# A change to a kernel

A Trainium2 kernel in raw Bass. Each change is traced through the code before it is run; then its result is given, and at the end why.

## The inputs

From the reference program:

~~~python
kernel_name = 'mk_prb_d1_jaxref_r8_c9dc63'
_drawn_inputs = setup_inputs
def setup_inputs(seed: int=0):
    np.random.seed(seed)
    _w = jnp.asarray
    def _L0_attn_setup():
        import jax, jax.numpy as jnp
        import numpy as np
        HEADS = 16
        SCALE = 8.0
        EPS = 1e-12
        def _l2norm(t):
            n = jnp.sqrt(jnp.sum(t * t, axis=-1, keepdims=True))
            return t / jnp.maximum(n, EPS)
        key = jax.random.key(seed)
        k0, k1, k2, k3, k4 = jax.random.split(key, 5)
        b, n, d = (1, 512, 128)
        w_scale = 1.0 / np.sqrt(d)
        return {'x': jax.random.normal(k0, (b, n, d), dtype=jnp.float32), 'Wq': jax.random.normal(k1, (d, d), dtype=jnp.float32) * w_scale, 'Wk': jax.random.normal(k2, (d, d), dtype=jnp.float32) * w_scale, 'Wv': jax.random.normal(k3, (d, d), dtype=jnp.float32) * w_scale, 'Wo': jax.random.normal(k4, (d, d), dtype=jnp.float32) * w_scale}
    _L0_attn_in = _L0_attn_setup()
    def _L0_ffn_setup():
        import jax, jax.numpy as jnp
        import numpy as np
        B, S, H, M, E, K = (4, 256, 128, 512, 8, 2)
        key = jax.random.key(seed)
        ks = jax.random.split(key, 6)
        x = jax.random.normal(ks[0], (B, S, H), dtype=jnp.float32)
        Wr = jax.random.normal(ks[1], (E, H), dtype=jnp.float32) * (1.0 / np.sqrt(H))
        W1 = jax.random.normal(ks[2], (E, M, H), dtype=jnp.float32) * np.sqrt(2.0 / (H + M))
        b1 = jax.random.normal(ks[3], (E, M), dtype=jnp.float32) * 1e-06
        W2 = jax.random.normal(ks[4], (E, H, M), dtype=jnp.float32) * np.sqrt(2.0 / (H + M))
        b2 = jax.random.normal(ks[5], (E, H), dtype=jnp.float32) * 1e-06
        return {'x': x, 'Wr': Wr, 'W1': W1, 'b1': b1, 'W2': W2, 'b2': b2}
    _L0_ffn_in = _L0_ffn_setup()
    _d = {'L0_attn_x': _L0_attn_in['x'], 'L0_attn_Wq': _L0_attn_in['Wq'], 'L0_attn_Wk': _L0_attn_in['Wk'], 'L0_attn_Wv': _L0_attn_in['Wv'], 'L0_attn_Wo': _L0_attn_in['Wo'], 'L0_ffn_Wr': _L0_ffn_in['Wr'], 'L0_ffn_W1': _L0_ffn_in['W1'], 'L0_ffn_b1': _L0_ffn_in['b1'], 'L0_ffn_W2': _L0_ffn_in['W2'], 'L0_ffn_b2': _L0_ffn_in['b2']}
    _x0 = _d['L0_attn_x']
    _d['L0_attn_x'] = jax.random.normal(jax.random.fold_in(jax.random.key(seed), 1), (16, 512, 128), dtype=_x0.dtype)
    del _x0
    return _d
def setup_inputs(seed=0):
    import zlib
    import numpy as np
    out = dict(_drawn_inputs(seed))
    spreads = {}
    factors = {}
    for name, (base, spread) in spreads.items():
        noise = np.random.default_rng([zlib.crc32(name.encode()), seed]).standard_normal(out[name].shape)
        drawn = base * np.exp(spread * noise) if base else spread * noise
        out[name] = jnp.asarray(drawn.astype(out[name].dtype))
    for name, factor in factors.items():
        out[name] = (out[name] * factor).astype(out[name].dtype)
    return out
~~~

## The kernel

This version passes the check below. Parts that the changes do not touch are left out, as marked.

~~~python
from contextlib import ExitStack
import concourse.bass as bass
from concourse import mybir
P = 128
ALU = mybir.AluOpType
ACT = mybir.ActivationFunctionType
AX = mybir.AxisListType
F32 = mybir.dt.float32
F16 = mybir.dt.float16
I32 = mybir.dt.int32
U16 = mybir.dt.uint16
def build(nc, x, Wq, Wk, Wv, Wo, Wr, W1, b1, W2_, b2, out):
    NB, N, D = x.shape
    E, M, _ = W1.shape
    H, DH = 16, D // 16
    TB = N // P
    T = NB * TB
    QH, NQ = 4, H // 4
    MC = M // P
    HP = P // 2
    TOPK = 2
    FJ = 2
    FT = FJ * P
    FSH = FT.bit_length() - 1
    FFN_TILES = (TOPK * NB * N + E * (FT - 1)) // FT
    SLOTS = FFN_TILES * FT
    HALF = NB // 2
# ... lines 28 to 30 left out
    BACK0 = RETURN0 + 4
    MOVES = TB * TOPK
    MORE = MOVES + 1
    SENT = MOVES + MORE * (HALF - 1)
    LEAD = 4
# ... lines 36 to 45 stand in the diff
    SELECT = 11
    UN, UW = 12, 3 * N
    KEPT = [0, 1, 2, 3, 4, 5, 6, 2, 3, 4, 5, 6]
    TILE_AT = (0, 3, 1, 2)
# ... lines 50 to 59 stand in the diff
        return [WHERE[name][0] for name in names]
# ... lines 61 to 75 stand in the diff
    with ExitStack() as ctx:
        def sb(name, shape, dt=F32):
            return ctx.enter_context(nc.sbuf_tensor(name, shape, dt))
        def sem(name):
            return ctx.enter_context(nc.semaphore(name))
        def sems(names):
            return [sem(n) for n in names.split()]
        def pair(name):
            return [sem(f"{name}{s}") for s in range(2)]
        def dram(name, shape, dt=F32):
            return nc.dram_tensor(name, shape, dt).ap()
# ... lines 87 to 89 left out
        slot_y = dram("slot_y", [SLOTS, D])
        chunks = slot_x.rearrange("(c r) d -> c (r d)", r=CHUNK)
        identf = sb("identf", [P, P])
# ... lines 93 to 99 stand in the diff
        wall = sb("wall", [P, WEND])
        wo = sb("wo", [P, D])
        wexp = sb("wexp", [P, E, WX])
        b1n = sb("b1n", [E * MC, P])
        acc = sb("acc", [P, T, D])
# ... lines 105 to 116 left out
        xts = sb("xts", [P, 2, 2, N])
        logits = sb("logits", [P, T, E])
        norms = sb("norms", [P, T, NQK])
        vp = xts[:].rearrange("p a s n -> p (a s n)")[:, 0:2 * TB * H // 2 * VW].rearrange("p (a m x) -> p a m x", a=2, x=VW)
        totals = xs[:, 0, 0].rearrange("p t d -> p (t d)").bitcast(F16)[:, 0:T * E].rearrange("p (c n) -> p c n", n=P)
        prob = sb("prob", [P, max(KEPT) + 1, UW])
# ... lines 123 to 125 left out
        sq = flat_prob[:, 2 * M:2 * M + 4 * TB * 2 * D].rearrange("p (a s t c) -> p a s t c", a=2, s=2, t=TB)
        split = flat_prob[:, 12 * N:12 * N + 2 * TB * D].bitcast(U16)\
# ... lines 128 to 148 left out
        pick = sb("pick", [P, P], F16)
# ... lines 150 to 156 stand in the diff
        qks = sb("qks", [P, 2, 2, NQ, N], F16)
        v = sb("v", [P, 2, TB * H, VW])
        rs = sb("rs", [P, N // 32, 2])
# ... lines 160 to 181 left out
        psum = ctx.enter_context(nc.psum_tensor("psum", [P, 8, 512], F32))
        flat_psum = psum[:].rearrange("p a n -> p (a n)")
# ... lines 184 to 186 left out
        ps_pick = psum[:, 7, 0:FFN_TILES]
        made = sem("made")
        w_in, wv_in, acc_in, b1_in, b2_in, wn_in = sems("w_in wv_in acc_in b1_in b2_in wn_in")
# ... lines 190 to 195 left out
        wtr_done, wt_ready, btr_done, bt_ready = sems("wtr_done wt_ready btr_done bt_ready")
        r_step, counted, totals_read, placed = sems("r_step counted totals_read placed")
        routed = sem("routed")
        residue_ready, later_ready = sems("residue_ready later_ready")
        gap_exp, = sems("gap_exp")
        pick_ready, picked, plan_ready = sems("pick_ready picked plan_ready")
# ... lines 202 to 208 stand in the diff
        rows_in, moved, xg_in, y_out = pair("rows_in"), pair("moved"), pair("xg_in"), pair("y_out")
        xgt_ready, w1_ready, w2_ready, hid_done = sems("xgt_ready w1_ready w2_ready hid_done")
        gelu_done, y_done, ys_ready = sems("gelu_done y_done ys_ready")
        block = ctx.enter_context(nc.Block())
        def some(count):
            return not isinstance(count, int) or count > 0
        def counted_by(eng, count):
            return count if isinstance(count, int) else eng.to_reg(count)
        def known(i, value):
            return isinstance(i, int) and i == value
        def at(i, n=1):
            return slice(i, i + n) if isinstance(i, int) else bass.ds(i, n)
# ... lines 221 to 224 left out
        def batch_cols(b):
            return xn_cols.rearrange("b d n -> d b n")[:, at(b), :].rearrange("d b n -> d (b n)")
# ... lines 227 to 261 left out
        def _(sp):
# ... lines 263 to 274 left out
            def store(i, par):
# ... lines 276 to 278 left out
                for s in range(2):
                    sp.wait_ge(xts_ready, 2 * i + s + 1)
                    sp.dma_start(batch_cols(2 * i + s), xts[:, par, s]).then_inc(cols_out[par][s], 16)
            def step(i, par, j):
                if not known(i, 0):
                    store(i - 1, 1 - par)
                load_weights(i)
# ... lines 286 to 308 stand in the diff
            sp.dma_start(b1n[:], b1.rearrange("e (c m) -> (e c) m", m=P)).then_inc(b1_in, 16)
            b2_all = b2.rearrange("e d -> (e d)").rearrange("(a e d) -> a e d", a=1, e=E).broadcast_to([P, E, D])
# ... lines 311 to 364 left out
            def body(b, par, second=False, last=False):
                if not last:
                    for t in range(TB):
                        if not second:
# ... lines 369 to 377 stand in the diff
                    if not known(b, HALF):
                        count = counted_by(sp, MOVES * (b - 1))
                        sp.wait_ge(made, 1)
                        sp.wait_ge(combined, count)
# ... lines 382 to 415 left out
            for h in range(2):
                sp.wait_ge(added, NB + h)
                first = TB * (NB - 1) + TB // 2 * h
                half = batch_rows(out, NB - 1)[:, TB // 2 * h:TB // 2 * (h + 1), :]
                sp.dma_start(half, acc[:, first:first + TB // 2, :]).then_inc(stored, 16)
            sp.wait_ge(stored, 16 * (NB + 1))
        @block.gpsimd
        def _(pool):
# ... lines 424 to 430 stand in the diff
            pool.iota(chunk_i[:], pattern=[[-P // E, E]], base=-P // E, channel_multiplier=1)
# ... lines 432 to 434 left out
            pool.memset(ones[:], 1.0).then_inc(made, 1)
            pool.wait_ge(made, 1)
            for m in (identf, identh):
                pool.affine_select(out=m[:], in_=m[:], compare_op=ALU.is_equal, fill=0.0, base=0,
# ... lines 439 to 445 stand in the diff
            pool.tensor_copy(my_chunk[:], chunk_i[:])
# ... lines 447 to 449 left out
            pool.memset(weight[:, 2 * E - 1:2 * E], 1.0 - E)
# ... lines 451 to 457 stand in the diff
            pool.memset(cnt[:], 0.0).then_inc(made, 1)
# ... lines 459 to 461 left out
            for c in range(T * E // P):
                same = residue[:].rearrange("p (a e) -> p a e", a=1).broadcast_to([P, T, E])
                ins = pool.affine_select(out=later[:, c], in_=same, compare_op=ALU.is_gt, fill=0.0, base=-P * c,
                                         pattern=[[E, T], [1, E]], channel_multiplier=-1)
            ins.then_inc(later_ready, 1)
            def sum_squares(i, par):
                if not (known(i, NB // 2 - 2) or known(i, NB // 2 - 1)):
                    count = counted_by(pool, 2 * i + 6)
# ... lines 470 to 531 left out
            def exps_done(count):
                count = counted_by(pool, count)
# ... lines 534 to 551 stand in the diff
            def send(b, k):
                if k in SENDS:
                    piece = MOVES + MORE * (b - 1) + SENDS.index(k)
# ... lines 555 to 618 left out
        def _(act):
# ... lines 620 to 623 left out
            def part_rows(i, s):
# ... lines 625 to 627 left out
                act.copy(split[:, s], whole[:, s]).then_inc(split_done, 1)
            def squares(i, par, s):
                for t in range(TB):
                    tile = TB * (2 * i + s) + t
# ... lines 632 to 638 stand in the diff
                for s in range(2):
                    act.wait_ge(ss_ready, 2 * i + s + 1)
                    act.activation(norms[:, at(TB * (2 * i + s), TB), :], sums[:, s], ACT.Sqrt, scale=1.0 / UP ** 2)\
# ... lines 642 to 694 left out
        def _(pe):
            pe.wait_ge(made, 2)
            def joint(i, par):
                for s in range(2):
                    pe.wait_ge(xts_ready, 2 * i + s + 1)
                    for t in range(TB):
# ... lines 701 to 707 stand in the diff
                    pe.wait_ge(xn_ready, 2 * i + s + 1)
                    if some(2 * i + s - 1):
                        pe.wait_ge(xts_ready, 2 * i + s - 1)
                    for t in range(TB):
# ... lines 712 to 718 stand in the diff
                if some(2 * i):
# ... lines 720 to 723 left out
                for c in range(MC):
                    mm = pe.transpose(psum[:, 7, c * P:(c + 1) * P], w2n[:, c * P:(c + 1) * P], identf[:])
                mm.then_inc(wtr_done, 1)
            stage_a(pe, step)
# ... lines 728 to 734 stand in the diff
                    if i == 0 and some(b - 2):
# ... lines 736 to 743 stand in the diff
                ap = ap[:, first:first + cols]
                return ap.rearrange("p (a c) -> p a c", c=HP)[:, ::-1, :] if kt == 2 else ap
            def scores(b, par, k):
# ... lines 747 to 750 left out
                if some(n - 1):
# ... lines 752 to 773 stand in the diff
            def weigh(b, par, c):
                chunk = CHUNKS[c]
                o = int(chunk[0])
                if c == 0:
                    pe.wait_ge(proj_evac, TB * (b + 1))
                    if known(b, 0):
                        pe.wait_ge(routed, 1)
# ... lines 781 to 787 stand in the diff
                            u, j = WHERE[f"p{g}"]
# ... lines 789 to 795 stand in the diff
                    for i in range(2):
                        kt, col, first, cols = FULL[int(chunk[2])][i]
                        for g in range(QH):
                            u, j = WHERE[f"{chunk}{g}"]
                            odd = (DH + 1) * (chunk[1] == "B")
# ... lines 801 to 807 stand in the diff
                pe.wait_ge(ot_ready, b + 1)
                pe.wait_ge(proj_evac, projected)
                for t in range(TB):
                    mm = pe.matmul(ps_out[:, t * D:(t + 1) * D], ot[:, t * P:(t + 1) * P], wo[:],
                                   start=True, stop=True)
                mm.then_inc(outp_done, 1)
# ... lines 814 to 844 left out
            pe.wait_ge(proj_evac, TB)
            def body(b, par, second=False, last=False):
                if known(b, HALF):
                    pe.wait_ge(gelu_done, MC * FFN_TILES)
                    pe.wait_ge(ys_ready, FFN_TILES)
# ... lines 850 to 885 stand in the diff
# ... lines 886 to 908 left out
# ... lines 909 to 915 stand in the diff
                pe.wait_ge(ot_ready, NB + h)
                for t in range(TB // 2 * h, TB // 2 * (h + 1)):
                    mm = pe.matmul(ps_last[h][:, t * D:(t + 1) * D], ot[:, t * P:(t + 1) * P], wo[:],
# ... lines 919 to 921 left out
        def _(dve):
# ... lines 923 to 1008 left out
            def next_step():
# ... lines 1010 to 1048 stand in the diff
                if some(b):
                    dve.wait_ge(qk_turned[t], 16 * b)
                whole_qk = qn[:].rearrange("p (s h) d -> p s h d", s=2)
                dve.tensor_copy(dup[:, t, :, :, 0:DH], whole_qk).then_inc(hi_done, 1)
                dve.wait_ge(hi_done, tile + 1)
                dve.tensor_tensor(dup[:, t, :, :, 3 * DH:4 * DH], whole_qk, dup[:, t, :, :, 0:DH], ALU.subtract)\
                    .then_inc(lo_done, 1)
                dve.wait_ge(lo_done, tile + 1)
                q_to = dup[:, t, 0].rearrange("p h (c d) -> p h c d", d=DH)
# ... lines 1058 to 1065 stand in the diff
                    dve.wait_ge(vp_made, 3)
# ... lines 1067 to 1077 stand in the diff
                select(T // ST - 1, c)
            dve.wait_ge(btr_done, 1)
            dve.tensor_copy(wexp[:, :, B1C:W2C], psum[:, 5, 0:E * MC].rearrange("p (e c) -> p e c", e=E))\
# ... lines 1081 to 1139 left out
            def pick_tiles():
                stepped(dve.tensor_scalar(past[:], ends[:].rearrange("p c e -> p (c e)"), tile_at[:], None, ALU.is_le))
                stepped(dve.tensor_tensor(past[:], past[:], weight[:], ALU.mult))
                stepped(dve.tensor_reduce(expert[:], past[:], AX.X, ALU.add))
                dve.tensor_scalar(pick[:], ones[:], expert[:], None, ALU.mult).then_inc(pick_ready, 1)
# ... lines 1145 to 1164 stand in the diff
                if some(b):
                    dve.wait_ge(ot_ready, b)
                dve.tensor_tensor(to_heads[:, half], of_heads,
                                  rs[:].rearrange("p j (x a) -> p j x a", a=1).broadcast_to([P, N // 32, 2, DH]),
                                  ALU.mult).then_inc(norm_done, 1)
            def turn_divided(b):
                dve.wait_ge(norm_done, 2 * b + 2)
                if some(b):
                    dve.wait_ge(outp_done, b)
                dve.transpose(ot, divided).then_inc(ot_ready, 1)
            def add_attention(b, combines):
                dve.wait_ge(outp_done, b + 1)
                if some(combines):
                    dve.wait_ge(combined, combines)
                if known(b, 0):
                    dve.wait_ge(acc_in, 16)
                a = acc[:, at(TB * b, TB), :]
                dve.tensor_tensor(a, ps_out.rearrange("p (t d) -> p t d", t=TB), a, ALU.add).then_inc(added, 1)
            def combine(m, j, part):
                for o in part:
                    c, t = o // TB, o % TB
                    if o == part[0]:
                        count = counted_by(dve, 8 * MOVES * (NB + m - j) + 16 * MOVES)
                        dve.wait_ge(made, 1)
                        dve.wait_ge(moved[j], count)
                    if c:
                        count = counted_by(dve, MOVES * m + o - TB + 1)
                        dve.wait_ge(made, 1)
                        dve.wait_ge(combined, count)
                    a = acc[:, at(TB * m + t), :]
                    r = rows[:, j, c, t:t + 1, :]
                    dve.scalar_tensor_tensor(out=a, in0=r, scalar=gate[:, c, at(TB * m + t)], in1=a,
                                             op0=ALU.mult, op1=ALU.add).then_inc(combined, 1)
            def body(b, par, second=False, last=False):
                fresh = known(b, 0) or known(b, HALF)
                def returned(first):
                    if second and not known(b, HALF):
# ... lines 1202 to 1241 stand in the diff
                        dve.wait_ge(hid_done, 2 * (k - 1))
                        dve.wait_ge(gelu_done, MC * (k - 1))
                    dve.tensor_copy(ws[:, s:s + 1, 0:W2C], wexp[:, at(e), 0:W2C]).then_inc(w1_ready, 1)
# ... lines 1245 to 1283 left out
                        copy_w2(k + 1, 1 - s, e)
# ... lines 1285 to 1290 stand in the diff
                        share_gates()
                with dve.Fori(2, BACK0 // 2) as i:
                    step(2 * i, 0)
                    step(2 * i + 1, 1)
                dve.wait_ge(added, HALF - 1)
                pieces = {}
                for m in range(HALF):
# ... lines 1298 to 1305 stand in the diff
                copy_y(FFN_TILES - 1, (FFN_TILES - 1) % 2)
# ... lines 1307 to 1342 left out
def kernel(**inputs):
# ... lines 1344 to 1348 left out
    for name in _INS:
        a = _np.ascontiguousarray(inputs[name])
        arrays[f"in_{name}"] = a
        args.append(nc.dram_tensor(f"in_{name}", a.shape, mybir.dt.from_np(a.dtype), kind="ExternalInput").ap())
    shape = arrays["in_L0_attn_x"].shape
    args.append(nc.dram_tensor("out_0", shape, F32, kind="ExternalOutput").ap())
# ... lines 1355 to 1357 left out
~~~

## The check

Each version is built for the chip and then run in the instruction-level simulator with its race detector on. The run must end, and the outputs must be finite and agree with the reference within bounds. A version can fail by a data race, a semaphore race, a deadlock, NaN or inf, wrong values, a read of memory that it has not written, or a refusal by the build. The simulator fills memory that was never written with NaN and refuses most reads of bytes that still belong to an earlier tile.

## Change 1, to the kernel above

~~~diff
--- before.py
+++ after.py
@@ -36,10 +36,7 @@
     SCALE, NORM_EPS, LN_EPS = 8.0, 1e-12, 1e-5
     UP = 64.0
     NQK = 2 * H
-    JC, WEND = E + 2 * D, E + 3 * D
-    KB = HP + E + D + HP
-    VB = KB + HP
-    NAT = N - WEND
+    WV0, WEND = E + 2 * D, E + 3 * D
     B1C, W2C, B2C = M, M + MC, 2 * M + MC
     WX = B2C + D
     ST = 4 * TB
@@ -50,10 +47,10 @@
     CHUNK = E * FT // P
     FULL = {1: [(0, HP, HP, N - HP), (3, 0, N - HP, HP)], 2: [(1, P + HP, P + HP, N - P - HP), (2, 0, 2 * P + HP, P + HP)]}
     MASK_AT = {1: 0, 2: P}
-    PIECES = ["p0 p1 0A10", "p2 p3 0A11", "0A12 0A13 0A20", "0A21 0A22 0A23", "0B10 0B11 0B12", "0B13 0B20 0B21",
-              "0B22 0B23 1A12", "1A13 1A10 1A11", "1A21 1A22 1A23", "1A20 1B10 1B11", "1B12 1B13 1B20", "1B21 1B22 1B23"]
+    PIECES = ["p0 p1 0A12", "p2 p3 0B12", "0A13 0B10 0A11", "0B13 0B11 0A10", "0B21 0A22 0B22", "0A23 0B20 0B23",
+              "0A21 0A20 1A12", "1B13 1B12 1B10", "1A11 1A10 1A13", "1B11 1A21 1A20", "1B21 1B22 1B20", "1A22 1B23 1A23"]
     WHERE = {piece: (u, j) for u, unit in enumerate(PIECES) for j, piece in enumerate(unit.split())}
-    CHUNKS = ["0A1", "0A2", "0B1", "0B2", "0p", "1p", "1A1", "1A2", "1B1", "1B2"]
+    CHUNKS = ["0p", "0A1", "0B1", "0B2", "0A2", "1p", "1A1", "1B1", "1B2", "1A2"]
     CN = len(CHUNKS)
     def units_of(chunk):
         names = [f"p{g}" for g in range(QH)] if chunk[1] == "p" else [f"{chunk}{g}" for g in range(QH)]
@@ -61,15 +58,14 @@
     LAST_USE = [max(c for c in range(CN) if u in units_of(CHUNKS[c])) for u in range(UN)]
     MASKS = []
     for unit in PIECES:
-        kinds = [piece[:3] if piece[0] != "p" else "" for piece in unit.split()]
-        MASKS.append([(kind, kinds.index(kind), kinds.count(kind)) for kind in dict.fromkeys(kinds) if kind])
+        kinds = [piece[2] if piece[0] != "p" else "" for piece in unit.split()]
+        MASKS.append([(int(kind), kinds.index(kind), kinds.count(kind)) for kind in dict.fromkeys(kinds) if kind])
     MASKED = [sum(len(m) for m in MASKS[:u + 1]) for u in range(UN)]
     MN = MASKED[-1]
-    KINDS = [kind[1] for masks in MASKS for kind, _, _ in masks]
     WV_PARTS = [(0, 0, QH), (QH * DH, 2 * QH, QH)]
     for o in range(2):
         for h in range(2):
-            WV_PARTS.append((VB + (QH * o + 2 * h) * DH, 2 * QH * o + QH + 2 * (1 - h), 2))
+            WV_PARTS.append(((2 * QH + QH * o + 2 * h) * DH, 2 * QH * o + QH + 2 * (1 - h), 2))
     def row_group(piece):
         return int(piece[3]) if piece[1] == "A" else int(piece[3]) ^ 2
     VW = 2 * DH + 2
@@ -93,7 +89,7 @@
         identh = sb("identh", [P, P], F16)
         before = sb("before", [P, P], F16)
         ones = sb("ones", [P, P], F16)
-        causal = sb("causal", [P, HP])
+        barred = sb("barred", [P, HP], F16)
         back = sb("back", [P, E])
         consti = sb("consti", [P, E + 1], I32)
         residue = sb("residue", [P, E], F16)
@@ -150,7 +146,7 @@
         slots = sb("slots", [P, T, TOPK], I32)
         gate = sb("gate", [P, TOPK, T])
         tile_i = sb("tile_i", [P, FFN_TILES], I32)
-        xt = sb("xt", [P, TB, P + HP])
+        xt = sb("xt", [P, N])
         rnb = sb("rnb", [P, TB, NQK])
         qn = sb("qn", [P, NQK, DH])
         dup = sb("dup", [P, TB, 2, H, 4 * DH], F16)
@@ -202,7 +198,7 @@
         xt_in, proj_done, rn_done, qn_done, proj_evac = sems("xt_in proj_done rn_done qn_done proj_evac")
         hi_done, dup_done = sems("hi_done dup_done")
         qk_turned = [sem(f"qk_turned{t}") for t in range(TB)]
-        scored, exp_done, masked, masked2, lo_done = sems("scored exp_done masked masked2 lo_done")
+        scored, exp_done, masked, lo_done = sems("scored exp_done masked lo_done")
         weighed, o_evac, wo_in, vp_made, vp_ready = sems("weighed o_evac wo_in vp_made vp_ready")
         rs_done, norm_done, ot_ready = sems("rs_done norm_done ot_ready")
         outp_done, added, idx_ready, combined, stored = sems("outp_done added idx_ready combined stored")
@@ -286,23 +282,18 @@
                 if not (known(i, NB // 2 - 2) or known(i, NB // 2 - 1)):
                     load_x(i + 2, par)
             load_x(0, 0)
-            sp.dma_start(wall[:, HP:HP + E], Wr.rearrange("e d -> d e"), allow_slow_non_contiguous=True).then_inc(w_in, 16)
-            sp.dma_start(wall[:, HP + E:HP + E + D], Wq).then_inc(w_in, 16)
-            slabs = Wk.rearrange("d (o s c) -> d s o c", s=2, c=QH * DH)
-            for side in range(2):
-                to = wall[:, KB + HP * (side - 1):KB + HP * side].rearrange("p (o c) -> p o c", o=2)
-                sp.dma_start(to, slabs[:, side]).then_inc(w_in, 16)
+            sp.dma_start(wall[:, 0:E], Wr.rearrange("e d -> d e"), allow_slow_non_contiguous=True).then_inc(w_in, 16)
+            sp.dma_start(wall[:, E:E + D], Wq).then_inc(w_in, 16)
+            sp.dma_start(wall[:, E + D:WV0], Wk).then_inc(w_in, 16)
             load_x(1, 1)
             for first, head, heads in WV_PARTS:
-                sp.dma_start(wall[:, first:first + heads * DH], Wv[:, head * DH:(head + heads) * DH])\
+                sp.dma_start(wall[:, WV0 + first:WV0 + first + heads * DH], Wv[:, head * DH:(head + heads) * DH])\
                     .then_inc(wv_in, 16)
             stage_a(sp, step)
             def load_xt(b):
                 if some(TB * b):
                     sp.wait_ge(proj_done, TB * b)
-                cols = batch_cols(b).rearrange("d (t c) -> d t c", t=TB)
-                sp.dma_start(xt[:, :, 0:P], cols).then_inc(xt_in, 16)
-                sp.dma_start(xt[:, :, P:P + HP], cols[:, :, 0:HP]).then_inc(xt_in, 16)
+                sp.dma_start(xt[:], batch_cols(b)).then_inc(xt_in, 16)
             sp.wait_ge(cols_out[0][0], 16 * (NB // 4))
             load_xt(0)
             store(NB // 2 - 1, 1)
@@ -369,9 +360,9 @@
                             rows_due(b, t)
                         if t == TB - 1 and known(b, HALF - 1):
                             first_tiles()
-                        elif t == TB - 1 and not known(b, NB - 2):
-                            load_xt(b + 2)
                         turn_qk(b + 1, t, 1 - par)
+                    if not (known(b, HALF - 1) or known(b, NB - 2)):
+                        load_xt(b + 2)
                 if not second:
                     rows_due(b, TB)
                 else:
@@ -424,7 +415,7 @@
             pool.memset(identf[:], 1.0)
             pool.memset(identh[:], 1.0)
             pool.memset(before[:], 1.0)
-            pool.memset(causal[:], 1.0)
+            pool.memset(barred[:], 0.0)
             pool.memset(v[:], 0.0)
             pool.iota(consti[:, 0:E], pattern=[[-1, E]], base=E, channel_multiplier=0)
             pool.iota(consti[:, E:], pattern=[[1, 1]], base=0, channel_multiplier=FT)
@@ -439,7 +430,7 @@
                                    pattern=[[-1, P]], channel_multiplier=1)
             pool.affine_select(out=before[:], in_=before[:], compare_op=ALU.is_gt, fill=0.0, base=0,
                                pattern=[[1, P]], channel_multiplier=-1)
-            pool.affine_select(out=causal[:], in_=causal[:], compare_op=ALU.is_ge, fill=0.0, base=HP,
+            pool.affine_select(out=barred[:], in_=barred[:], compare_op=ALU.is_ge, fill=-60000.0, base=HP,
                                pattern=[[1, HP]], channel_multiplier=-1).then_inc(made, 1)
             pool.affine_select(out=my_expert[:], in_=my_expert[:], compare_op=ALU.is_ge, fill=0.0, base=0,
                                pattern=[[-P // E, E]], channel_multiplier=1).then_inc(blank_made, 1)
@@ -451,7 +442,7 @@
             pool.memset(weight[:, 3 * E - 1:3 * E], 0.0)
             pool.memset(v[:, :, :, DH:DH + 1], 1.0)
             pool.wait_ge(blank_made, 1)
-            pool.affine_select(out=causal[0:HP, :], in_=causal[0:HP, :], compare_op=ALU.is_ge, fill=0.0, base=0,
+            pool.affine_select(out=barred[0:HP, :], in_=barred[0:HP, :], compare_op=ALU.is_ge, fill=-60000.0, base=0,
                                pattern=[[1, HP]], channel_multiplier=-1)
             pool.affine_select(out=my_expert[:], in_=my_expert[:], compare_op=ALU.is_gt, fill=0.0, base=P // E,
                                pattern=[[P // E, E]], channel_multiplier=-1)
@@ -534,18 +525,12 @@
                 pool.wait_ge(made, 1)
                 pool.wait_ge(exp_done, count)
             def mask(b, k):
-                for i, (kind, first, n) in enumerate(MASKS[k]):
-                    nth = MASKED[k] - len(MASKS[k]) + i
-                    if KINDS[nth] != KINDS[nth - 1] and not (nth == 0 and known(b, 0)):
-                        count = counted_by(pool, MN * b + nth)
-                        pool.wait_ge(made, 1)
-                        pool.wait_ge(masked, count)
+                for kind, first, n in MASKS[k]:
                     exps_done(UN * b + k + 1)
-                    spot = MASK_AT[int(kind[2])]
-                    parts, base = (P, HP) if kind[1] == "A" else (HP, 0)
-                    p = prob[0:parts, KEPT[k], first * N:(first + n) * N]
+                    spot = MASK_AT[kind]
+                    p = prob[:, KEPT[k], first * N:(first + n) * N]
                     p = p.rearrange("p (r c) -> p r c", r=n)[:, :, spot:spot + P]
-                    pool.affine_select(out=p, in_=p, compare_op=ALU.is_ge, fill=0.0, base=base,
+                    pool.affine_select(out=p, in_=p, compare_op=ALU.is_ge, fill=0.0, base=HP,
                                        pattern=[[0, n], [0, 2], [1, HP]], channel_multiplier=-1).then_inc(masked, 1)
             SENDS = (0, 1, 3, 4, 5, 6, 8, 9, 11)
             BACKS = (0, 1, 3, 4, 6, 7, 9, 10)
@@ -632,7 +617,7 @@
                     if t == 0 and some(2 * i + s - 3):
                         act.wait_ge(ss_ready, 2 * i + s - 3)
                     act.wait_ge(joint_done, tile + 1)
-                    act.activation(sq[:, par, s, t, :], psum[:, 2 + t, E:JC], ACT.Square)
+                    act.activation(sq[:, par, s, t, :], psum[:, 2 + t, E:WV0], ACT.Square)
                     act.copy(logits[:, at(tile), :], psum[:, 2 + t, 0:E].rearrange("p (a e) -> p a e", a=1))\
                         .then_inc(sq_ready, 1)
             def roots(i):
@@ -701,7 +686,7 @@
                         tile = TB * (2 * i + s) + t
                         if some(tile - TB + 1):
                             pe.wait_ge(sq_ready, tile - TB + 1)
-                        pe.matmul(psum[:, 2 + t, 0:JC], xts[:, par, s, t * P:(t + 1) * P], wall[:, HP:HP + JC],
+                        pe.matmul(psum[:, 2 + t, 0:WV0], xts[:, par, s, t * P:(t + 1) * P], wall[:, 0:WV0],
                                   start=True, stop=True).then_inc(joint_done, 1)
             def step(i, par, j):
                 for s in range(2):
@@ -712,7 +697,7 @@
                         mm = pe.transpose(psum[:, s, t * P:(t + 1) * P], xns[:, s, t, :], identf[:])
                     mm.then_inc(tr_done, 1)
                 if known(i, 1):
-                    pe.wait_ge(w_in, 64)
+                    pe.wait_ge(w_in, 48)
                 if not known(i, 0):
                     joint(i - 1, 1 - par)
                 pe.wait_ge(wn_in, 32 * (i + 1))
@@ -728,7 +713,7 @@
             def project(b, i):
                 t = tile_of(b, i)
                 if i == 0:
-                    pe.wait_ge(xt_in, 32 * (b + 1))
+                    pe.wait_ge(xt_in, 16 * (b + 1))
                 if not known(b, 0):
                     if i == 0 and known(b, 1):
                         pe.wait_ge(routed, 1)
@@ -736,8 +721,7 @@
                         pe.wait_ge(added, b - 2)
                     pe.wait_ge(proj_evac, TB * b + i)
                 bank = psum[:, t, :] if known(b, 0) else psum[:, 7, :]
-                pe.matmul(bank[:, NAT:NAT + KB], xt[:, t, 0:P], wall[:, 0:KB], start=True, stop=True)
-                pe.matmul(bank[:, NAT + KB:], xt[:, t, HP:HP + P], wall[:, KB:WEND], start=True, stop=True)\
+                pe.matmul(bank[:, 0:3 * D], xt[:, t * P:(t + 1) * P], wall[:, E:WEND], start=True, stop=True)\
                     .then_inc(proj_done, 1)
             pairs = [v[:, i].rearrange("p (m j) x -> p m (j x)", j=2) for i in range(2)]
             def queries(ap, kt, first, cols):
@@ -752,22 +736,25 @@
                     pe.wait_ge(exp_done, n - 1)
                 s = score[k % 2]
                 names = PIECES[k].split()
-                for c in range(2 * TB if names[0][0] == "p" else 0):
-                    o, kt = c // TB, c % TB
-                    for side in range(2):
-                        for j in range(2):
-                            g = 32 * (int(names[j][1]) ^ 2 * side)
-                            low = slice(kt * P, kt * P + HP)
-                            keys = slice(kt * P + HP * side, kt * P + HP * (side + 1))
-                            pe.matmul(s[HP * side:HP * (side + 1), j * N + c * HP:j * N + (c + 1) * HP],
-                                      qks[g:g + 32, par, 1, o + 2 * side, keys],
-                                      qks[g:g + 32, par, 0, 2 * o + side, low], start=True, stop=True)
+                if names[0][0] == "p":
+                    bias = barred[:].rearrange("p (a c) -> p a c", a=1).broadcast_to([P, 2 * TB, HP])
+                    for j in range(2):
+                        pe.matmul(s[:, j * N:(j + 1) * N], identh[:], bias, start=True, stop=False, skip_group_check=True)
+                    for c in range(2 * TB):
+                        o, kt = c // TB, c % TB
+                        low = slice(kt * P, kt * P + HP)
+                        for side in range(2):
+                            for j in range(2):
+                                g = 32 * (int(names[j][1]) ^ 2 * side)
+                                pe.matmul(s[HP * side:HP * (side + 1), j * N + c * HP:j * N + (c + 1) * HP],
+                                          qks[g:g + 32, par, 1, 2 * o + side, low], qks[g:g + 32, par, 0, 2 * o + side, low],
+                                          start=False, stop=True, skip_group_check=True)
                 full = [(j, name) for j, name in enumerate(names) if name[0] != "p"]
                 for i in range(2):
                     for j, name in sorted(full, key=lambda x: -int(x[1][2])):
                         kt, col, first, cols = FULL[int(name[2])][i]
                         g, slab = 32 * row_group(name), 2 * int(name[0]) + (name[1] == "B")
-                        keys = qks[g:g + 32, par, 1, int(name[0]) + 2 * (name[1] == "B"), kt * P:(kt + 1) * P]
+                        keys = qks[g:g + 32, par, 1, slab, kt * P:(kt + 1) * P]
                         mm = pe.matmul(s[:, j * N + col:j * N + col + cols], keys,
                                        queries(qks[g:g + 32, par, 0, slab], kt, first, cols), start=True, stop=True)
                 mm.then_inc(scored, 1)
@@ -781,7 +768,7 @@
                 if c in (0, 5) and some(2 * b + o):
                     pe.wait_ge(o_evac, 2 * b + o)
                 if chunk[1] == "p":
-                    pe.wait_ge(masked2, 2 * b + 2)
+                    pe.wait_ge(exp_done, UN * b + 2)
                     pe.wait_ge(vp_ready, b + 1)
                     for kt in range(TB):
                         for g in range(QH):
@@ -789,7 +776,7 @@
                             col = j * N + (TB * o + kt) * HP
                             mm = pe.matmul(ps_o[32 * g:32 * g + VW, kt * P:kt * P + HP],
                                            vp[:, par, kt * H // 2 + QH * o + g, :], prob[:, KEPT[u], col:col + HP],
-                                           start=(c == 5 and kt == 0), stop=(c == 4 and kt == TB - 1),
+                                           start=(kt == 0), stop=False,
                                            skip_group_check=True)
                 else:
                     pe.wait_ge(masked, MN * b + MASKED[max(units_of(chunk))])
@@ -801,7 +788,7 @@
                             mm = pe.matmul(queries(ps_o[32 * g:32 * g + VW], kt, first, cols),
                                            pairs[par][:, kt * H // 2 + QH * o + g, odd:odd + VW],
                                            prob[:, KEPT[u], j * N + col:j * N + col + cols],
-                                           start=(c == 0 and i == 0), stop=(c == CN - 1 and i == 1),
+                                           start=False, stop=(c in (4, CN - 1) and i == 1),
                                            skip_group_check=True)
                 mm.then_inc(weighed, 1)
             def out_project(b, projected):
@@ -850,36 +837,47 @@
                 fresh = known(b, 0) or known(b, HALF)
                 for k in range(UN):
                     scores(b, par, k)
-                    if k == 0 and not fresh:
-                        weigh(b - 1, 1 - par, 7)
+                    if k == 1 and not last and not known(b, 0):
+                        project(b + 1, 0)
+                    elif k == 2 and not fresh:
                         weigh(b - 1, 1 - par, 8)
-                    elif k == 2 and not fresh:
-                        weigh(b - 1, 1 - par, 9)
-                    elif k in (1, 3, 5, 7) and not last and not known(b, 0):
-                        project(b + 1, k // 2)
-                    elif k in (3, 5, 7) and known(b, 0):
-                        project(b + 1, k // 2 - 1)
-                    elif k in (4, 6, 8):
-                        weigh(b, par, k // 2 - 2)
+                    elif k == 3:
+                        if not fresh:
+                            weigh(b - 1, 1 - par, 9)
+                        if not last:
+                            project(b + 1, 0 if known(b, 0) else 1)
+                    elif k == 4:
+                        weigh(b, par, 0)
+                    elif k == 5:
+                        if not last:
+                            project(b + 1, 1 if known(b, 0) else 2)
+                        weigh(b, par, 1)
+                    elif k == 6:
+                        weigh(b, par, 2)
+                    elif k == 7:
+                        if not last:
+                            project(b + 1, 2 if known(b, 0) else 3)
+                        weigh(b, par, 3)
+                    elif k == 8 and known(b, 0):
+                        project(b + 1, 3)
+                    elif k == 8 and known(b, 1):
+                        pe.wait_ge(pick_ready, 1)
+                        pe.wait_ge(proj_evac, TB * (b + 2))
+                        pe.matmul(ps_pick, pick[:], identh[:, 0:FFN_TILES], start=True, stop=True).then_inc(picked, 1)
                     elif k == 9:
-                        weigh(b, par, 3)
                         weigh(b, par, 4)
-                        if known(b, 1):
-                            pe.wait_ge(pick_ready, 1)
-                            pe.wait_ge(proj_evac, TB * (b + 2))
-                            pe.matmul(ps_pick, pick[:], identh[:, 0:FFN_TILES], start=True, stop=True).then_inc(picked, 1)
-                    elif k == 10 and not known(b, 0):
                         if known(b, 1):
                             pe.wait_ge(wo_in, 16 * 4 * QH)
                             pe.wait_ge(plan_ready, 1)
-                        out_project(b - 1, TB * (b + 1) if last else TB * (b + 2))
-                    elif k == 11:
+                        if not known(b, 0):
+                            out_project(b - 1, TB * (b + 1) if last else TB * (b + 2))
+                    elif k == 10:
                         weigh(b, par, 5)
                         weigh(b, par, 6)
-                    if known(b, 0) and k == 8:
-                        project(b + 1, 3)
+                    elif k == 11:
+                        weigh(b, par, 7)
             def between():
-                for c in range(7, CN):
+                for c in range(8, CN):
                     weigh(HALF - 1, 1, c)
                 def hidden(k, s):
                     pe.wait_ge(xgt_ready, k + 1)
@@ -909,7 +907,7 @@
                 expert_tiles(pe, step)
                 outputs(FFN_TILES - 1, (FFN_TILES - 1) % 2)
             attention(pe, body, between)
-            for c in range(7, CN):
+            for c in range(8, CN):
                 weigh(NB - 1, 1, c)
             pe.wait_ge(added, NB - 1)
             for h in range(2):
@@ -1010,39 +1008,31 @@
                 nonlocal steps
                 steps += 1
                 return steps
-            def scale_of(b):
-                if some(TB * b):
+            def scale_of(b, to):
+                if some(TB * b) and not (isinstance(b, int) and b > HALF):
                     dve.wait_ge(qn_done, TB * b)
-                own = norms[:, at(TB * b, TB), 0:NQK - H // 2]
-                dve.tensor_scalar(rnb[:, :, 0:NQK - H // 2], own, NORM_EPS / UP, None, ALU.max)
-                for half in range(2):
-                    here, there = slice(HP * half, HP * (half + 1)), slice(HP * (1 - half), HP * (2 - half))
-                    ins = dve.tensor_scalar(rnb[here, :, NQK - H // 2:], norms[there, at(TB * b, TB), NQK - H // 2:],
-                                            NORM_EPS / UP, None, ALU.max)
-                ins\
-                    .then_inc(rn_done, 1)
+                dve.tensor_scalar(to, norms[:, at(TB * b, TB), :], NORM_EPS / UP, None, ALU.max).then_inc(rn_done, 1)
                 dve.wait_ge(rn_done, 2 * b + 1)
-                dve.reciprocal(rnb[:], rnb[:]).then_inc(rn_done, 1)
-            def unload(b, par, i):
+                dve.reciprocal(to, to).then_inc(rn_done, 1)
+            def unload(b, par, i, late=False):
                 tile, t = TB * b + i, tile_of(b, i)
                 if i == 0:
-                    dve.wait_ge(rn_done, 2 * b + 2)
+                    dve.wait_ge(rn_done, 2 * NB if late else 2 * b + 2)
                 dve.wait_ge(proj_done, tile + 1)
                 if some(tile):
                     dve.wait_ge(lo_done, tile)
                 bank = psum[:, t, :] if known(b, 0) else psum[:, 7, :]
-                scale = rnb[:, t, :].rearrange("p (h a) -> p h a", a=1).broadcast_to([P, NQK, DH])
-                dve.tensor_tensor(qn[:], bank[:, NAT + HP + E:NAT + VB].rearrange("p (h d) -> p h d", d=DH), scale, ALU.mult)\
+                scale = norms[:, at(TB * b + t), :].rearrange("p t (h a) -> p (t h) a", a=1) if late else \
+                    rnb[:, t, :].rearrange("p (h a) -> p h a", a=1)
+                scale = scale.broadcast_to([P, NQK, DH])
+                dve.tensor_tensor(qn[:], bank[:, 0:2 * D].rearrange("p (h d) -> p h d", d=DH), scale, ALU.mult)\
                     .then_inc(qn_done, 1)
                 if some(CN * (b - 2)):
                     dve.wait_ge(weighed, CN * (b - 2) + (CN - 1 if t in (0, 3) else CN))
                 elif known(b, 2):
                     dve.wait_ge(weighed, CN - 1 if t in (0, 3) else CN)
                 to = v[:, par, t * H:(t + 1) * H, 0:DH].rearrange("p (m j) d -> p j m d", j=2)
-                first = t * N + NAT if known(b, 0) else 7 * N + NAT - VB + HP
-                values = flat_psum[:, first:first + 2 * VB].rearrange("p (j x) -> p j x", j=2)
-                values = values[:, :, 0:HP] if known(b, 0) else values[:, :, VB - HP:VB]
-                dve.tensor_copy(to, values.rearrange("p j (m d) -> p j m d", d=DH)).then_inc(proj_evac, 1)
+                dve.tensor_copy(to, bank[:, 2 * D:3 * D].rearrange("p (j m d) -> p j m d", j=2, d=DH)).then_inc(proj_evac, 1)
             def halve(b, i):
                 tile, t = TB * b + i, tile_of(b, i)
                 dve.wait_ge(qn_done, tile + 1)
@@ -1058,8 +1048,8 @@
                 k_to = dup[:, t, 1].rearrange("p h (c d) -> p h c d", d=DH)
                 dve.tensor_copy(q_to[:, :, 1:3, :], q_to[:, :, ::-3, :])
                 dve.tensor_copy(k_to[:, :, 1:3, :], k_to[:, :, ::3, :]).then_inc(dup_done, 1)
-            def prepare(b, par, i):
-                unload(b, par, i)
+            def prepare(b, par, i, late=False):
+                unload(b, par, i, late)
                 halve(b, i)
             def share_values(b, par):
                 if known(b, 0):
@@ -1067,11 +1057,11 @@
                 dve.wait_ge(proj_evac, TB * (b + 1))
                 first = v[0:HP, par].rearrange("p (m j) x -> p j m x", j=2)[:, 0, :, 0:DH]
                 dve.tensor_copy(vp[0:HP, par, :, 0:DH], first)
-                second_half = v[HP:P, par].rearrange("p (m j) x -> p j m x", j=2)[:, 1, :, 0:DH]
-                dve.tensor_copy(vp[HP:P, par, :, DH + 1:2 * DH + 1], second_half).then_inc(vp_ready, 1)
+                other = v[0:HP, par].rearrange("p (m j) x -> p j m x", j=2)[:, 1, :, 0:DH]
+                dve.tensor_copy(vp[HP:P, par, :, DH + 1:2 * DH + 1], other).then_inc(vp_ready, 1)
             select(T // ST - 2, 1)
             dve.wait_ge(norms_ready, 1)
-            scale_of(0)
+            scale_of(0, rnb[:])
             prepare(0, 0, 0)
             prepare(0, 0, 1)
             for c in range(TOPK):
@@ -1145,20 +1135,17 @@
             def write_plan():
                 dve.wait_ge(picked, 1)
                 dve.tensor_copy(tile_i[:], ps_pick).then_inc(plan_ready, 1)
-            def mask_both(b, k):
-                dve.wait_ge(exp_done, UN * b + k + 1)
-                p = prob[:, KEPT[k], 0:2 * N].rearrange("p (a c) -> p a c", c=HP)
-                dve.tensor_tensor(p, p, causal[:].rearrange("p (a c) -> p a c", a=1).broadcast_to([P, 2 * N // HP, HP]),
-                                  ALU.mult).then_inc(masked2, 1)
             by_block = by_token.rearrange("p (j r) -> p j r", r=32)
             of_heads = by_block[:, :, 0:VW].rearrange("p j (x y) -> p j x y", x=2)[:, :, :, 0:DH]
             to_heads = divided.rearrange("p (j h x y) -> p h j x y", h=2, x=2, y=DH)
-            def divide(b, half):
+            def evacuate(b, half):
                 k = 2 * b + half
                 dve.wait_ge(weighed, CN * b + CN // 2 * (half + 1))
                 if some(k):
                     dve.wait_ge(norm_done, k)
                 dve.transpose(by_token, ps_o).then_inc(o_evac, 1)
+            def divide(b, half):
+                k = 2 * b + half
                 dve.wait_ge(o_evac, k + 1)
                 dve.reciprocal(rs[:], by_block[:, :, DH:VW:DH + 1]).then_inc(rs_done, 1)
                 dve.wait_ge(rs_done, k + 1)
@@ -1202,40 +1189,43 @@
                         combine(b - 1, 1 - par, range(first, first + 2))
                 if known(b, 0):
                     share_values(0, 0)
+                if not (second or known(b, HALF)):
+                    scale_of(b + 1, rnb[:])
                 if not last:
-                    scale_of(b + 1)
-                returned(0)
-                if not last:
-                    prepare(b + 1, 1 - par, 0)
+                    prepare(b + 1, 1 - par, 0, second)
                 if not fresh:
+                    evacuate(b - 1, 1)
+                if last:
                     divide(b - 1, 1)
                     turn_divided(b - 1)
-                if not last:
-                    prepare(b + 1, 1 - par, 1)
-                mask_both(b, 0)
-                mask_both(b, 1)
-                returned(2)
-                if not last:
-                    prepare(b + 1, 1 - par, 2)
-                returned(4)
-                if not last:
-                    prepare(b + 1, 1 - par, 3)
-                    share_values(b + 1, 1 - par)
-                returned(6)
+                else:
+                    prepare(b + 1, 1 - par, 1, second)
+                    prepare(b + 1, 1 - par, 2, second)
+                    if not fresh:
+                        divide(b - 1, 1)
+                        turn_divided(b - 1)
+                    prepare(b + 1, 1 - par, 3, second)
                 if known(b, 0):
                     pick_tiles()
                 if known(b, 1):
                     write_plan()
+                evacuate(b, 0)
                 divide(b, 0)
+                if not last:
+                    share_values(b + 1, 1 - par)
+                returned(0)
                 if not known(b, 0):
-                    add_attention(b - 1, MOVES * b if second else 0)
+                    add_attention(b - 1, MOVES * (b - 1) + 2 if second and not known(b, HALF) else 0)
+                returned(2)
+                returned(4)
+                returned(6)
                 if last:
                     combine(b, par, range(2))
             def between():
                 dve.wait_ge(b2_in, 16)
                 dve.wait_ge(bt_ready, 1)
                 dve.wait_ge(wt_ready, 2 * (NB // 2))
-                dve.wait_ge(weighed, CN * (HALF - 1) + 7)
+                dve.wait_ge(weighed, CN * (HALF - 1) + 8)
                 def copy_w1(k, s):
                     e = dve.value_load(tile_i[0:1, at(k)], min_val=0, max_val=E - 1)
                     if some(k - 1):
@@ -1285,6 +1275,7 @@
                 for k in range(4):
                     step(k, k % 2)
                     if k == 0:
+                        evacuate(HALF - 1, 1)
                         divide(HALF - 1, 1)
                         turn_divided(HALF - 1)
                     if k == 2:
@@ -1298,8 +1289,12 @@
                     first = BACK0 + 7 * (m // 2) + 3 * (m % 2)
                     pieces[first] = m, range(MOVES // 2)
                     pieces[first + 1] = m, range(MOVES // 2, MOVES)
+                free = [k for k in range(2 * (BACK0 // 2), FFN_TILES) if k not in pieces]
                 for k in range(2 * (BACK0 // 2), FFN_TILES):
                     step(k, k % 2)
+                    if k in free[:NB - HALF - 1]:
+                        m = HALF + 1 + free.index(k)
+                        scale_of(m, norms[:, TB * m:TB * (m + 1), :])
                     if k in pieces:
                         m, part = pieces[k]
                         combine(m, m % 2, part)
~~~

### Trace

1. Hunks in order.
 - Constants: `JC`, `KB`, `VB`, `NAT` go and `WV0` comes. `PIECES` and `CHUNKS` are reordered. `MASKS` is keyed by an int and `KINDS` is gone.
 - `causal` F32 becomes `barred` F16. `xt` becomes `[P, N]`. `masked2` is removed.
 - SP: plain `Wk` load, `w_in` total 48, one `xt` DMA per batch, later `load_xt`.
 - Pool: `barred` filled with -60000, and `mask` covers only whole pieces.
 - ACT and PE: `wall` columns, one projection matmul, bias matmul in `scores`, `weigh` flags, a new step table.
 - DVE: `scale_of(b, to)` with `norms` in place for late batches, one-copy value evacuation, `divide` split into `evacuate` and `divide`, body reordered, `add_attention` moved between the `returned` calls.

2. Weights. DMAs on `w_in`: `Wr`, `Wq` and `Wk`, 3 x 16 = 48, matching `pe.wait_ge(w_in, 48)`. `wall` is WEND = 8 + 384 = 392 wide. `WV_PARTS` starts at 0, 32 * 1 = 32 as `QH * DH`, then (8 + 4o + 2h) * 8 = 64, 80, 96, 112, with widths 32, 32 and 16 each: 128 columns with no hole. `xt_in` is 16 per batch and the wait is 16(b+1). This closes.

3. Keys. `Wk` is now in natural head order, so slab 2o + side serves K as it serves Q. Pair pieces take `low` keys for both sides. Side 1 lands on partitions 64 to 127, and `vp[HP:P]` is filled from `v[0:HP]`, the same low tokens. Both agree. The copy has a single input, so no pair of SBUF inputs differs in quadrant.

4. Bias. The first select on `barred` keeps HP + c - p >= 0; the second, on rows 0 to 63, keeps c - p >= 0. Row 70 keeps c >= 6, row 3 keeps c >= 3: causal in both halves. -60000 is within fp16. Is PE ordered after the second select? PE's first score depends on DVE work that follows `norms_ready`, which follows Pool's later `ss_ready`. In PSUM, the bias matmul with `start=True` covers the whole bank j, setting its bits, and each 64 x 64 block with `start=False` then adds once. The Trainium skill's PSUM page says a matmul without `first_mm` adds where the bit is set, so the sum is right.

5. `weigh` flags. Chunk c=0 ("0p") has `start=True` only at kt=0. In each quadrant it clears the bits of the bank; later chunks find clear bits on new columns and set bits on old ones. c=5 begins the second half the same way, after `o_evac`. This is the first-in-bank idiom and it closes.

6. Does the step order deadlock? In a middle body b, `project(b+1,0)` runs at k=1. `prepare(b+1,..,0)` then waits weighed CN(b-1)+9, met by `weigh(b-1,..,8)` at k=2. `weigh(..,9)` at k=3 gives 10(b-1)+10 for `evacuate(b-1,1)`, which gives `o_evac` 2b, needed by `weigh(b,par,0)` at k=4. `weigh(b,par,4)` at k=9 meets `evacuate(b,0)`'s 10b+5. `out_project(b-1)` follows at k=9 and needs `ot_ready` b and `proj_evac` TB(b+2); both are produced by DVE before `evacuate(b,0)`. No cycle shows.

7. Late scales. FFN_TILES = (16384 + 2040)//256 = 71. Batches 0 to 8 give `rn_done` 18, and batches 9 to 15 in place add 14, total 32 = 2*NB. Are there seven free steps? Pieces sit at offsets 0, 1, 3, 4, 7, 8, 10, 11, ... from BACK0, so offsets 2, 5, 6, 9, 12, 13, 16 are free. The last piece is at offset 25, so seven fit. The SP branch `if not second: ... else:` with its `known(b, HALF)` test indicates `second` holds at b = 8, so batch 9 reads the scaled `norms`.

8. Split of `divide`. `evacuate` waits `norm_done` k before rewriting `by_token`; `divide` waits `o_evac` k+1 before reading it. `rs` is rewritten only after an `evacuate` that waited for the earlier product. Closed.

9. `add_attention` now stands after `returned(0)` and before `returned(2)`. TB = 4, MOVES = 8. Take b = 9, m = 8.
 - `returned(0)` combines o = 0, 1 on `acc` tiles 32 and 33; `combined` goes from 64 to 66.
 - `add_attention(8, 66)` waits `combined` 66, covering its read of tiles 32 and 33, and writes tiles 32 to 35 with `.then_inc(added, 1)`.
 - `returned(2)` calls `combine(8, ., range(2, 4))`. For o = 2, c = 0 and t = 2: it waits `made` and `moved[j]`, then `scalar_tensor_tensor` reads and writes `acc` tile 34.

10. Does any wait order o = 2 after the add? The `if c:` wait on `combined` is skipped, since c = 0. The `moved[j]` count is `8 * MOVES * (NB + m - j) + 16 * MOVES`, with no term in `part`; it was already met at o = 0, before the add was issued. No wait on `added` stands in `combine` or in `returned`, whose body is just the `second` test and the call. No other DVE instruction lies between.

11. Is DVE queue order enough? The Trainium skill's VectorE page says the DRAIN does not make a same-engine read after write safe, with stale values measured when no semaphore intervenes. The code agrees: `dve.wait_ge(added, HALF - 1)` guards the combines among the expert tiles, `scale_of` waits `rn_done` between its two operations, and `combine` itself waits `combined` for c = 1. Before the change the add stood after all four `returned` calls with `MOVES * b`, so the reverse order was covered.

12. Other pieces of the same spot. o = 3 follows o = 2 with no wait on the add either. o = 4 waits `combined` 65, met before the add, while o = 6 waits 67, which o = 2 itself raises. At b = 8, `add_attention(7, 0)` drops its wait on `combined`, but DVE waits on its own later increments, such as `qn_done`, lie between. The pair add to o = 2 repeats for b = 9 through the second half.

13. Forecast: layout, bias, counts and step order hold as far as the printed lines show. The fault expected first is the unordered write and read of `acc` tile 34 on DVE at b = 9, present on every schedule; the race detector should report it as a memory race ahead of any value comparison.

Verdict before the run: it fails with a data race (chance of passing: 12 in 100).

### Result

The version failed with a data race.

~~~text
RaceCondition: Single-core race (core 0)
READ(acc) without proper synchronization with prior op WRITE(acc) which is DVE instruction #1061, but this READ is only synchronized with DVE instructions through #1060.
Prior Instruction I-10774 : DVE TensorTensor wait:S[combined]>=R[DVE_tmp_10771] out=[dt.float32@acc_set:R[DVE_tmp_10748][[8192, 128], [1, 512]]] in=[dt.float32@psum_set+3584:[[4096, 128], [1, 512]], dt.float32@acc_set:R[DVE_tmp_10748][[8192, 128], [1, 512]]] op=AluOpType.add  update:S[added]++1
Current Instruction I-10785 : DVE TensorScalarPtr out=[dt.float32@acc_set:R[DVE_tmp_10783][[8192, 128], [1, 128]]] in=[dt.float32@rows_set+256:[[2048, 128], [1, 128]], dt.float32@gate_set:R[DVE_tmp_10788][[128, 128], [1, 1]], dt.float32@acc_set:R[DVE_tmp_10783][[8192, 128], [1, 128]]] op0=AluOpType.mult reverse0=False op1=AluOpType.add reverse1=False apply_transpose=False is_tensor_scalar_addr=False is_scalar_tensor_tensor=True is_tensor_tensor_scan=False negate_second_output=False  update:S[combined]++1
~~~

## Trying a fix

Steps 9 to 11 of the trace found it: instruction #1061, I-10774, is `add_attention` with its `combined` wait and `added` increment, and I-10785 is the o = 2 `combine`, reading `acc` unwaited. Step 12's o = 3 shares it. DVE must wait on `added` before `returned(2)`.

~~~diff
--- before.py
+++ after.py
@@ -1217,4 +1217,5 @@
                 if not known(b, 0):
                     add_attention(b - 1, MOVES * (b - 1) + 2 if second and not known(b, HALF) else 0)
+                    dve.wait_ge(added, b)
                 returned(2)
                 returned(4)
~~~

`add_attention(b - 1, ...)` raises `added` to b, so the new wait completes exactly that add before o = 2 to 7 touch `acc`. Its producer is already issued, so it closes no cycle. The earlier `combined` wait covers o = 0 and 1. The main risk is a second fault after b = 9, likely in the left-out tail, where the split of `divide` or the new step order may not fit. Chance of passing: 77 in 100.

The patched version passed the check.

The pass confirms that the missing order on `added` was the only fault that this check finds in the change; it was not run on a chip. The wait cures the race and keeps the add between the pieces. It stands outside the `second` test, so b = 1 to 8 also wait though no `returned` piece follows there. Placing it under `second and not known(b, HALF)`, the condition of `returned`, would avoid this.

## Why change 1 failed

The deciding rule is the message's, and the Trainium skill's VectorE page agrees: queue order with DRAIN does not make a same-engine read after write safe. The check asks for a semaphore wait that orders the read after the write, and none stood between the add and the o = 2 combine.

Before the change the add followed all four `returned` calls and waited `MOVES * b`, so no piece of that batch came after it.

Harm on a chip is unclear: the measured stale reads were of a scalar operand and of a writer's tail, while this pair reads columns 256 to 383 of 512.

The trace in hindsight. Steps 9 and 10 decided it: they named the add, the o = 2 combine, the count 66 and the skipped wait. Step 4's order through `ss_ready` rests on left-out Pool lines, and step 7's "indicates" that `second` holds at b = 8 is an inference. The patched version keeps the bias matmuls, step table and late scales, so the check accepts them. Step 12's o = 3 had no report of its own; the patched version's wait on `added` covers it. The tail that the forecast feared brought no fault to light.

To carry over. When an in-place update is moved between pieces of another in-place chain on the same bytes and engine, check for a semaphore wait that gives the order on both sides, directly or through a later increment: earlier pieces before it, and it before the later pieces.
